# A change to a kernel

A Trainium2 kernel in raw Bass. Each change is traced through the code before it is run; then its result is given, and at the end why.

## The inputs

From the reference program:

~~~python
kernel_name = 'mk_prb_d2_jaxref_r8_741ee9'
~~~

The reference program's inputs, by name, type and shape:

~~~text
L0_attn_x: float32 [4, 1024, 128]
L0_attn_wq: float32 [128, 128]
L0_attn_bq: float32 [128]
L0_attn_wk: float32 [128, 128]
L0_attn_bk: float32 [128]
L0_attn_wv: float32 [128, 128]
L0_attn_bv: float32 [128]
L0_attn_wo: float32 [128, 128]
L0_attn_bo: float32 [128]
L0_ffn_router_w: float32 [7, 128]
L0_ffn_routing_bias: float32 [7]
L0_ffn_sw1: float32 [352, 128]
L0_ffn_sw2: float32 [128, 352]
L0_ffn_sw3: float32 [352, 128]
L0_ffn_ew1: float32 [7, 352, 128]
L0_ffn_ew2: float32 [7, 128, 352]
L0_ffn_ew3: float32 [7, 352, 128]
L1_attn_w_in: float32 [384, 128]
L1_attn_b_in: float32 [384]
L1_attn_w_out: float32 [128, 128]
L1_attn_b_out: float32 [128]
L1_ffn_theta: float32 [128, 128]
L1_ffn_phi: float32 [128, 128]
L1_ffn_theta_noise: float32 [128, 128]
L1_ffn_phi_noise: float32 [128, 128]
~~~

## The kernel

This version passes the check below. Parts that the changes do not touch are left out, as marked.

~~~python
from contextlib import ExitStack
import concourse.bass as bass
import numpy as np
from concourse import mybir
F32 = mybir.dt.float32
BF16 = mybir.dt.bfloat16
I32 = mybir.dt.int32
U32 = mybir.dt.uint32
ALU = mybir.AluOpType
ACT = mybir.ActivationFunctionType
AX = mybir.AxisListType.X
P = 128
B, N, D = 4, 1024, 128
H = 16
HD = D // H
NT = N // P
# ... lines 17 to 19 left out
PER_BATCH = H // GROUP
E, I = 7, 352
NE = E + 1
EPS = 1e-5
VW = HD + 1
CH = NT
CHG = GROUP * CH
PAIRS = [(1, 0), (2, 0), (0, 0), (0, 1), (0, 2), (1, 1)]
PART_ROWS = [[slice(0, 3), slice(3, 6, 2), slice(4, 5)], [slice(2, 5), slice(0, 6, 5), slice(1, 2)]]
SUM_ROW = len(PAIRS) * HD
ROWS = SUM_ROW + 6
SIDES = [slice(0, 64), slice(64, 128)]
SCALE1 = float(1.0 / np.sqrt(HD))
LIMITS = [1296.0, 80.0]
# ... lines 34 to 46 stand in the diff
    return n < HEADS - H and 12 <= s < 124 and s % 5 == 1 or n >= HEADS - GROUP and i >= LAST_PARTS[-1][0]
LAST_GROUP = (H - GROUP) * NT
def tile_at(b, s):
# ... lines 50 to 60 left out
NEWTON, NEWTON_PLACE = 448, 1
# ... lines 62 to 76 left out
class Chain:
    def __init__(self, eng, sem, base=0):
        self.eng, self.sem, self.count = eng, sem, base
    def step(self, instruction):
        instruction.then_inc(self.sem, 1)
        self.count += 1
    def wait(self):
        self.eng.wait_ge(self.sem, self.count)
class Order:
    def __init__(self, full, free, tiles):
        self.full, self.free, self.tiles = full, free, tiles
        self.made, self.turn, self.slot, self.of = [0] * len(full), [0] * len(free), 0, {}
    def again(self):
        new = Order(self.full, self.free, self.tiles)
        new.made, new.turn, new.slot, new.of = list(self.made), list(self.turn), self.slot, dict(self.of)
        return new
    def begin(self, pe, key, slot=None):
        if slot is None:
            slot, self.slot = self.slot, (self.slot + 1) % RING
        if self.turn[slot]:
            pe.wait_ge(self.free[slot], self.turn[slot])
        kind = int(slot == AUX)
        self.made[kind], self.turn[slot] = self.made[kind] + 1, self.turn[slot] + 1
        self.of[key] = (kind, self.made[kind], slot, self.turn[slot])
        return self.tiles[slot]
    def fills(self, key):
        return self.full[self.of[key][0]]
    def filled(self, eng, key):
        kind, made, slot, _ = self.of[key]
        eng.wait_ge(self.full[kind], made)
        return self.tiles[slot]
    def release(self, key):
        return self.free[self.of[key][2]]
    def emptied(self, eng, key):
        _, _, slot, turn = self.of[key]
        eng.wait_ge(self.free[slot], turn)
# ... lines 113 to 116 left out
def build(nc, d):
    with ExitStack() as ctx, ExitStack() as scores_ctx, ExitStack() as room:
        left = lambda n, s, t=F32: ctx.enter_context(nc.sbuf_tensor(n, s, t))
        right = lambda n, s, t=F32: room.enter_context(nc.sbuf_tensor(n, s, t, side="right"))
        sem = lambda n: nc.alloc_semaphore(name=n)
        def packed(pack, alloc):
            out = {}
            for kind, widths in PACKS[pack].items():
                tile, at_col = alloc(f"{pack}_{kind}", [P, sum(widths.values())]), 0
                out[kind] = tile
                for n, width in widths.items():
                    out[n] = tile[:, at_col:at_col + width]
                    at_col += width
# ... lines 130 to 136 stand in the diff
        ones_col, power, bq0s, mcol, top, neg = (columns[:, i:i + 1] for i in range(6))
        stats, mv, rstd = left("stats", [P, NT, 6]), left("mv", [P, NT, 2]), left("rstd", [P, NT])
        stk0 = [left(f"stk0_{i}", [P, 2, N], BF16) for i in range(2)]
        val = [left(f"val{i}", [P, CH, VW]) for i in range(GROUP)]
        ot, rden, attg = left("ot", [P, 256]), left("rden", [P, GROUP, NT]), left("attg", [P, NT, 32])
        den = [left(f"den{i}", [P, GROUP, NT]) for i in range(2)]
        wsum = [left(f"wsum{i}", [P, GROUP, NT]) for i in range(2)]
        zeros = attg[:, :, :].rearrange("p t w -> p (t w)")
        scores = lambda n, s, t=F32: scores_ctx.enter_context(nc.sbuf_tensor(n, s, t))
        S = [scores(f"scores{i}", [P, CH * N]) for i in range(GROUP - 1)]
# ... lines 147 to 162 left out
        early = packed("early", right)
        x0 = [right(f"x0_{i}", [P, NT, D]) for i in range(2)]
        xt0, qf0, kf0 = right("xt0", [P, N]), right("qf0", [P, N]), right("kf0", [P, N])
        qp0, kp0 = right("qp0", [P, 3, N], BF16), right("kp0", [P, 3, N], BF16)
        sq, sk = right("sq", [P, N]), right("sk", [P, N])
# ... lines 168 to 178 stand in the diff
        X[0] = right("X0", [P, NT, D])
        at, att_t = right("at", [P, NT, D]), right("att_t", [P, N])
        late = packed("late", right)
        cs = right("cs", [P, 2 * D])
        V1[0] = right("V0", [P, NT, D])
        mag[0] = right("mag0", [P, NT, D])
        ysh, yro = right("ysh", [P, NT, D]), right("yro", [P, NT, D])
        qp1, kp1 = right("qp1", [P, 3, N], BF16), right("kp1", [P, 3, N], BF16)
        stk1 = [right(f"stk1_{i}", [P, 2, N], BF16) for i in range(GROUP)]
# ... lines 188 to 197 left out
        angles_in, early_in, fixed_in, limit_in, rows_in, cs_stored = (
            sem(n) for n in ("angles_in", "early_in", "fixed_in", "limit_in", "rows_in", "cs_stored"))
        reduced, trig_done, filled_const, ones_made, ones_stored, places_clear, zeroed, scaled = (
            sem(n) for n in ("reduced", "trig_done", "filled_const", "ones_made", "ones_stored", "places_clear",
                             "zeroed", "scaled"))
        dve_steps, held, flag_ready = sem("dve_steps"), sem("held"), sem("flag_ready")
        pool_steps = sem("pool_steps")
        ring_full, aux_full = sem("ring_full"), sem("aux_full")
        ring_free = [sem(f"ring_free{i}") for i in range(RING + 1)]
        x_in, x_half = [sem(f"x_in{i}") for i in range(2)], sem("x_half")
        xg_stored = [sem(f"xg_stored{i}") for i in range(2)]
        var_ready, std_ready, xn_ready = (sem(n) for n in ("var_ready", "std_ready", "xn_ready"))
        sq_ready, q_split, k_split, sump_ready = (
            sem(n) for n in ("sq_ready", "q_split", "k_split", "sump_ready"))
        root_first, gram_half, turn_half, q_heads, q_rest, k_heads, squares, sum_heads = (
            sem(n) for n in ("root_first", "gram_half", "turn_half", "q_heads", "q_rest", "k_heads", "squares",
                             "sum_heads"))
        q_half, k_half, sum_half = (sem(n) for n in ("q_half", "k_half", "sum_half"))
        first_rows, first_sums, ang_steps = (sem(n) for n in ("first_rows", "first_sums", "ang_steps"))
        half_rooted = sem("half_rooted")
        newton_steps, newton_done = sem("newton_steps"), sem("newton_done")
        q_stored, k_stored, sum_stored, v_stored = (
            sem(n) for n in ("q_stored", "k_stored", "sum_stored", "v_stored"))
        stk_in = [sem(f"stk_in{i}") for i in range(2)]
        val_in = [sem(f"val_in{i}") for i in range(GROUP)]
        root_done, exp_done, pv_done, ot_ready, turned, rden_ready, att_ready, att_out = (
            sem(n) for n in ("root_done", "exp_done", "pv_done", "ot_ready", "turned", "rden_ready", "att_ready",
# ... lines 225 to 232 stand in the diff
            sem("b_" + n) for n in ("shared_added", "routed_added", "var", "std", "xn"))
        q_split1, k_split1, q_stored1, k_stored1, v1_out, mixed, mag_half = (
            sem("b_" + n) for n in ("q_split", "k_split", "q_stored", "k_stored", "v", "mixed", "mag_half"))
        zeroed1, exp1_done, summed, inv_done, w_done, weighed = (
            sem("a1_" + n) for n in ("zeroed", "exp", "summed", "inv", "w", "weighed"))
        stk1_in = [sem(f"stk1_in{i}") for i in range(GROUP)]
        mag_root, mag_added, f_added, out_done = (sem("f_" + n) for n in ("mag_root", "mag_added", "added", "out"))
        g_in, g_s, g_copied, g_root, g_max, g_exp, g_turn, g_pt, g_pv, g_rd, g_att, g_out, g_slot = (
            sem("g_" + n) for n in ("in", "s", "copied", "root", "max", "exp", "turn", "pt", "pv", "rd", "att",
                                    "out", "slot"))
        g1_in, g1_s, g1_max, g1_neg, g1_exp, g1_free = (
            sem("g1_" + n) for n in ("in", "s", "max", "neg", "exp", "free"))
# ... lines 245 to 258 left out
        def store_stack(sp, layer, side, parts, b, done, lo=0, hi=P):
# ... lines 260 to 265 left out
        def store_sums(sp, b, done, lo=0, hi=H):
# ... lines 267 to 308 left out
        def pe_turn0(pe, o, b):
# ... lines 310 to 315 left out
            mm.then_inc(ring_full, 1)
        def pe_project0(pe, o, b, name):
# ... lines 318 to 321 left out
            mm.then_inc(ring_full, 1)
        def pe_value0(pe, o, b):
# ... lines 324 to 327 left out
            mm.then_inc(ring_full, 1)
        def pe_route0(pe, o, b):
# ... lines 330 to 333 left out
            mm.then_inc(ring_full, 1)
        def pe_sums0(pe, o, b):
# ... lines 336 to 346 left out
            mm.then_inc(ring_full, 1)
# ... lines 348 to 452 left out
        def dve_first_q(dve, o):
# ... lines 454 to 458 left out
            nc.vector.scalar_tensor_tensor(out=qf0[:, HALVES[1]], in0=tile[:, HALVES[1]], scalar=bq0s,
                                           in1=qp0[:, 0, HALVES[1]], op0=ALU.add, op1=ALU.subtract
                                           ).then_inc(o.release(("q0", 0)), 1)
        def dve_first(dve, o, chain):
# ... lines 463 to 470 left out
            nc.vector.scalar_tensor_tensor(out=kf0[:], in0=tile, scalar=early["bk0"], in1=kp0[:, 0, :],
                                           op0=ALU.add, op1=ALU.subtract).then_inc(o.release(("k0", 0)), 1)
            tile = o.filled(dve, ("sums0", 0))
            for i, cols in enumerate(HALVES):
                dve.wait_ge(sum_heads, i + 1)
                rest = nc.vector.tensor_tensor(sums[:, cols], tile[0:64, cols], sump[:, 0, cols], ALU.subtract)
            rest.then_inc(o.release(("sums0", 0)), 1)
# ... lines 478 to 490 left out
        def load_sums0(eng, n, side, slot, done):
            eng.dma_start(stk0[slot][side.start + SUM_ROW:side.start + ROWS], d["sums0"][n]).then_inc(done, 16)
# ... lines 493 to 502 left out
        def pe_scores0(pe, o, group, place, j):
# ... lines 504 to 510 left out
            mm.then_inc(ring_full, 1)
# ... lines 512 to 532 left out
        def dve_keep_distances(dve, o, group, place, j):
            tile = o.filled(dve, ("qk", group, place, j))
            if group:
                dve.wait_ge(pv_done, CHG * (group - 1) + place * CH + j + 1)
# ... lines 537 to 539 left out
            nc.vector.tensor_scalar(S[place][:, j * N:(j + 1) * N], tile, 1e-12, None,
                                    ALU.max).then_inc(o.release(("qk", group, place, j)), 1)
        def dve_take_out(dve, group, place):
            dve.wait_ge(pv_done, CHG * group + (place + 1) * CH)
            nc.vector.tensor_copy(ot[:], pvb[place % 2][:, 0:256]).then_inc(ot_ready, 1)
        def dve_divide(dve, group, place):
# ... lines 546 to 551 left out
            nc.vector.tensor_tensor(attg[:, :, place * HD:(place + 1) * HD], t[:, :, 0:HD],
                                    bcast(rden[:, place, :], 2, HD), ALU.mult).then_inc(att_ready, 1)
# ... lines 554 to 556 left out
                dst = d["att0"][group].rearrange("(c t p) w -> t p c w", c=4, t=2)[t]
                pool.dma_start(dst, attg[:, 4 * t:4 * t + 4, :]).then_inc(att_out, 16)
        def by_newton(group, place):
            return group in NEWTON_ROUNDS and place == NEWTON_PLACE
        def pool_roots(pool, o, chain, group):
            o.emptied(pool, ("qk", group, NEWTON_PLACE, 0))
            y, h = root_y[:], root_h[:]
            for i in range(2):
                x = S[NEWTON_PLACE][:, i * NEWTON:(i + 1) * NEWTON]
                chain.step(nc.gpsimd.tensor_scalar(y.bitcast(I32), x.bitcast(I32), -0.5, NEWTON_BITS, ALU.mult, ALU.add))
                chain.wait()
                for _ in range(3):
                    chain.step(nc.gpsimd.tensor_tensor(h, x, y, ALU.mult))
                    chain.wait()
                    chain.step(nc.gpsimd.tensor_tensor(h, h, y, ALU.mult))
                    chain.wait()
                    chain.step(nc.gpsimd.tensor_scalar(h, h, -0.5, 1.5, ALU.mult, ALU.add))
                    chain.wait()
                    chain.step(nc.gpsimd.tensor_tensor(y, y, h, ALU.mult))
# ... lines 576 to 599 left out
        def act_first_exp(act):
            half = S[0][:, CH // 2 * N:CH * N]
            act.wait_ge(root_done, 1)
            nc.scalar.activation(half, half, ACT.Exp, scale=-1.0).then_inc(exp_done, 1)
# ... lines 604 to 609 left out
        def act_exp0(act, group, place):
# ... lines 611 to 613 left out
            nc.scalar.activation(S[place][:], S[place][:], ACT.Exp, scale=-1.0).then_inc(exp_done, 1)
        def clear_places(sp):
            sp.wait_ge(filled_const, 1)
            for lo, hi in CLEARS:
                sp.dma_start(d["xg"][(SHARED + lo) * P:(SHARED + hi) * P, :]
# ... lines 619 to 629 stand in the diff
        cnt, ranks, run = part(P, TOK, E), part(P, TOK, E), [part(P, TOK, E) for _ in range(2)]
# ... lines 631 to 637 stand in the diff
                sp.dma_start(tile, d[name]).then_inc(router_in, 16)
        def act_odds(act):
            act.wait_ge(clipped, 1)
            nc.scalar.activation(pr, LG[:, :, :], ACT.Exp, scale=-1.0).then_inc(odds_ready, 1)
        def pe_rank(pe, o):
            tile = o.begin(pe, ("rank", 0))
            pe.wait_ge(router_in, 64)
            pe.wait_ge(chosen, 1)
            one_hot = LG[:, :, :].rearrange("p t e -> p (t e)")
            nc.tensor.matmul(tile[:, 0:TOK * E], tri, one_hot, start=True, stop=True)
            nc.tensor.matmul(tile[:, 512:512 + TOK * E], all_ones, one_hot, start=True, stop=True).then_inc(ring_full, 1)
        def dve_clip(dve, o):
            o.emptied(dve, ("route0", B - 1))
            nc.vector.tensor_scalar(LG[:, :, :], LG[:, :, :], -50.0, 50.0, ALU.max, ALU.min).then_inc(clipped, 1)
        def dve_choose(dve, chain):
# ... lines 653 to 672 left out
            nc.vector.tensor_tensor(LG[:, :, :], pr, bcast(inv, 2, E), ALU.is_equal).then_inc(chosen, 1)
# ... lines 674 to 690 left out
        def dve_keep_ranks(dve, o):
# ... lines 692 to 695 left out
            nc.vector.tensor_copy(run[0], counts).then_inc(o.release(("rank", 0)), 1)
        def pool_place(pool, o, chain):
# ... lines 698 to 716 left out
            width = TOK // 2
# ... lines 718 to 748 left out
            nc.gpsimd.tensor_copy(expert[:, SHARED:TILES], ex).then_inc(routed, 1)
        def load_own_tokens(sp):
            sp.dma_start(tokens.rearrange("p (t c) -> p t c", c=D), rows_of("xg", 0, B * N)).then_inc(tok_in, 16)
        def pool_scatter(pool, part):
            if part == 0:
                pool.wait_ge(tok_in, 16)
                pool.wait_ge(routed, 1)
                pool.wait_ge(places_clear, 16 * len(CLEARS))
            for t in range(4 * part, 4 * part + 4):
                pool.indirect_dma_start(
                    out=d["xg"][:, :], out_offset=bass.IndirectOffsetOnAxis(ap=pos[:, t:t + 1], axis=0),
                    in_=tokens[:, t * D:(t + 1) * D], in_offset=None).then_inc(placed, 16)
# ... lines 761 to 770 stand in the diff
            if results > 0:
                sp.wait_ge(y_stored, 16 * results)
            if v >= ROUTED_JOBS:
                sp.wait_ge(placed, 16 * TOK)
# ... lines 775 to 823 stand in the diff
            nc.vector.tensor_copy(xjt[:], tile[:, 0:JOBS * P]).then_inc(o.release(("tokens", v)), 1)
# ... lines 825 to 848 stand in the diff
            nc.vector.tensor_copy(yj[:, :, :], tile[:, 0:JOBS * P].rearrange("p (j c) -> p j c", c=D)
                                  ).then_inc(o.release(("down", v)), 1)
        def pool_store_jobs(pool, o, v):
            o.emptied(pool, ("down", v))
            first = (v - FIRST_JOBS) * JOBS
            pool.dma_start(d["yg"][first * P:(first + JOBS) * P, :].rearrange("(j p) c -> p j c", p=P),
                           yj[:, :, :]).then_inc(y_stored, 16)
        Y_ALL = 16 * (LAST_JOBS - FIRST_JOBS + 1)
# ... lines 857 to 872 left out
        def pool_gather(pool, b):
            if b:
                pool.wait_ge(k_split1, b)
            for t in range(b * NT, (b + 1) * NT):
                pool.indirect_dma_start(
                    out=yro[:, t - b * NT, :], out_offset=None, in_=d["yg"][:, :],
                    in_offset=bass.IndirectOffsetOnAxis(ap=pos[:, t:t + 1], axis=0)).then_inc(yro_in, 16)
# ... lines 880 to 888 left out
        def dve_keep_att(dve, o, b):
            tile = o.filled(dve, ("aturn", b))
            nc.vector.tensor_copy(att_t[:], tile).then_inc(o.release(("aturn", b)), 1)
# ... lines 892 to 909 left out
        def dve_add_att(dve, o, b):
            tile = o.filled(dve, ("awo", b))
            dve.wait_ge(X_in, 16 * (b + 1))
            nc.vector.tensor_tensor(X[b][:, :, :], X[b][:, :, :], tile.rearrange("p (t c) -> p t c", c=D), ALU.add
                                    ).then_inc(o.release(("awo", b)), 1)
# ... lines 915 to 936 left out
        def dve_normalise1(dve, o, b, t):
# ... lines 938 to 940 left out
            nc.vector.tensor_scalar(xn1[:, t, :], X[b][:, t, :], mv[:, t, 0:1], rstd[:, t:t + 1],
                                    ALU.subtract, ALU.mult).then_inc(xn1_ready, 1)
# ... lines 943 to 951 left out
        def dve_keep_turned1(dve, o, b):
            tile = o.filled(dve, ("turn1", b))
            nc.vector.tensor_copy(xt1[:], tile).then_inc(o.release(("turn1", b)), 1)
# ... lines 955 to 963 left out
        def dve_keep_q1(dve, o, b):
            tile = o.filled(dve, ("q1", b))
            nc.vector.tensor_scalar(qf1, tile, late["bq1"], None, ALU.add).then_inc(o.release(("q1", b)), 1)
# ... lines 967 to 970 left out
        def dve_keep_k1(dve, o, b):
            tile = o.filled(dve, ("k1", b))
            nc.vector.tensor_scalar(kf1, tile, late["bk1"], None, ALU.add).then_inc(o.release(("k1", b)), 1)
# ... lines 974 to 1067 left out
        def dve_weigh(dve, u, part, number, sums_ready, count):
            side, b, blocks = u % 2, u // PER_BATCH, slice(*part)
# ... lines 1070 to 1138 left out
        def dve_add_last(dve, o, number):
# ... lines 1140 to 1142 left out
            nc.vector.tensor_tensor(tokens_of, tokens_of, tile[:, 0:(hi - lo) * P].rearrange("p (t c) -> p t c", c=D),
                                    ALU.add).then_inc(o.release(("fwo", B - 1, number)), 1)
        def store_last(sp, number):
            lo, hi = ((B - 1) * N + t * P for t in LAST_PARTS[number])
            sp.dma_start(d["out"][lo:hi, :].rearrange("(t p) c -> p t c", p=P),
                         X[B - 1][:, slice(*LAST_PARTS[number]), :]).then_inc(out_done, 16)
# ... lines 1149 to 1162 left out
        def general0(eng, which):
# ... lines 1164 to 1167 left out
            with eng.Fori(0, GROUPS) as u:
                with eng.Fori(0, GROUP) as h:
# ... lines 1170 to 1186 left out
                    for i in range(NT) if which in ("pe", "act", "dve") else ():
# ... lines 1188 to 1206 left out
                        if which == "dve":
# ... lines 1208 to 1219 left out
                            nc.vector.tensor_scalar(attg[:, i, 0:HD], pvb[0][:, 0:HD], rden[:, 0, 0:1], None,
                                                    ALU.mult).then_inc(g_att, 1)
                        if which == "act":
# ... lines 1223 to 1225 left out
                            nc.scalar.activation(S[0][:, 0:N], S[0][:, 0:N], ACT.Exp, bias=mcol,
                                                 scale=-1.0).then_inc(g_exp, 1)
        def general1(eng, which, u):
            for h in range(GROUP):
# ... lines 1230 to 1235 left out
                for i in range(NT):
# ... lines 1237 to 1243 left out
                    if which == "dve":
# ... lines 1245 to 1247 left out
                        nc.vector.tensor_scalar(neg, top, -SCALE1, None, ALU.mult).then_inc(g1_neg, 1)
                        eng.wait_ge(g1_exp, k + 1)
                    if which == "act":
                        eng.wait_ge(g1_neg, k + 1)
                        if h == 0 and i == 0 and u >= 2:
                            eng.wait_ge(weighed, u - 1)
                        nc.scalar.activation(ring[0][:], ring[0][:], ACT.Exp, scale=SCALE1, bias=neg,
# ... lines 1255 to 1261 stand in the diff
        LAST_OUT_AT, LAST_TURN_AT, LAST_DIVIDE_AT = 10, 14, 13
        FTURN_AT, ATURN_AT, AWO_AT, FWO_AT = 10, 18, 26, 36
# ... lines 1264 to 1314 left out
        def _(pe):
# ... lines 1316 to 1325 left out
            nc.tensor.matmul(tile[:, 512:516], limit["heads"], sizes[:], start=True, stop=True).then_inc(ring_full, 1)
# ... lines 1327 to 1337 left out
            def general(pe):
# ... lines 1339 to 1347 left out
                    pe_sums0(pe, o, b)
                o.all_free(pe)
# ... lines 1350 to 1363 stand in the diff
                    pe_prepare1(pe, o, b)
                o.all_free(pe)
# ... lines 1366 to 1369 left out
                    at_once(pe_turn_end(pe, o, b, None))
                    at_once(pe_project_end(pe, o, b, None))
# ... lines 1372 to 1378 stand in the diff
                            pe_values0(pe, r - 1, place, j)
                            if j == 3 and place:
                                pe_turn_out0(pe, r - 1, place - 1)
# ... lines 1382 to 1394 stand in the diff
                        pe_turn0(pe, o, r + 1)
                        for name in "qk":
# ... lines 1397 to 1411 stand in the diff
                        at_once(pe_turn_att(pe, o, 0, None))
                        at_once(pe_project_att(pe, o, 0, None))
# ... lines 1414 to 1491 left out
        def _(sp):
# ... lines 1493 to 1501 left out
            def general(sp):
# ... lines 1503 to 1524 left out
                sp.wait_ge(places_clear, 16 * len(CLEARS))
                general0(sp, "sp")
# ... lines 1527 to 1535 stand in the diff
                for b in range(B):
                    load_residual(sp, b)
# ... lines 1538 to 1548 left out
            def fast(sp):
# ... lines 1550 to 1556 left out
                for r in range(GROUPS):
                    for place in range(GROUP):
# ... lines 1559 to 1562 left out
                        if r:
                            sp.wait_ge(pv_done, CHG * (r - 1) + (place + 1) * CH)
# ... lines 1565 to 1568 left out
                        if place == 1 and r == 0:
                            sp.wait_ge(v_stored, 16)
                            for first in range(GROUP):
                                load_values(sp, first, first)
                            store_tokens(sp, 0)
                        if place == 2 and r == 0:
                            clear_places(sp)
                        if place == 0 and 1 <= r < B:
# ... lines 1577 to 1583 stand in the diff
                                load_tokens(sp, o, r + 2)
                        if place == 2 and 1 <= r < B:
                            store_prepared_sums(sp, r)
                            if r == FIRST_JOBS:
                                wait_prepared(sp, B - 1)
                                for stored in xg_stored:
                                    sp.wait_ge(stored, 16 * B // 2)
                                load_router(sp)
                                load_shared_weights(sp)
                                load_jobs(sp, o, r, r - 1 - FIRST_JOBS)
                                load_own_tokens(sp)
                        if place == 1:
                            if FIRST_JOBS < r <= LAST_JOBS:
                                load_jobs(sp, o, r, r - 1 - FIRST_JOBS)
                            if r == LAST_JOBS + 1:
                                o.emptied(sp, ("up", LAST_JOBS, JOBS - 1))
# ... lines 1600 to 1605 stand in the diff
                sp.wait_ge(zeroed1, GROUP)
                store_prepared_q1(sp, 0)
# ... lines 1608 to 1611 left out
                for n in range(HEADS - GROUP):
                    b, h = divmod(n, H)
                    if h == 0 and b + 1 < B:
                        if b == 0:
                            sp.wait_ge(pv_done, CHG * GROUPS)
# ... lines 1617 to 1678 left out
        def _(pool):
# ... lines 1680 to 1700 left out
            def general(pool):
# ... lines 1702 to 1715 left out
                pool.wait_ge(y_stored, Y_ALL)
# ... lines 1717 to 1783 left out
        def _(dve):
# ... lines 1785 to 1787 left out
            nc.vector.memset(zeros, 0.0).then_inc(filled_const, 1)
# ... lines 1789 to 1803 left out
            nc.vector.tensor_scalar(bq0s, early["bq0"], -2.0, None, ALU.mult).then_inc(scaled, 1)
# ... lines 1805 to 1811 left out
            nc.vector.tensor_copy(masked[:], tile[:, 0:4 * P]).then_inc(first_order.release(("gram", 0)), 1)
# ... lines 1813 to 1832 left out
            nc.vector.tensor_reduce(counted_in[:], tile[0:1, 512:516], axis=AX, op=ALU.add
                                    ).then_inc(first_order.release(("count", 0)), 1)
# ... lines 1835 to 1872 left out
            def general(dve):
# ... lines 1874 to 1885 left out
                    pass
                dve_keep_ranks(dve, o)
# ... lines 1888 to 1895 stand in the diff
                    dve_keep_att(dve, o, b)
                    dve_add_att(dve, o, b)
# ... lines 1898 to 1904 left out
            def fast(dve):
                o, chain = fast_order, Chain(dve, dve_steps, done)
                for r in range(GROUPS):
# ... lines 1908 to 1920 left out
                    if r < B - 1:
                        project0(o, r + 1)
                        if r == 1:
# ... lines 1924 to 1932 stand in the diff
                        dve_keep_down(dve, o, r - 1)
                    if FIRST_JOBS <= r <= LAST_JOBS:
# ... lines 1935 to 2003 left out
def kernel(L0_attn_x, L0_attn_wq, L0_attn_bq, L0_attn_wk, L0_attn_bk, L0_attn_wv, L0_attn_bv,
# ... lines 2005 to 2010 left out
    w_in = np.asarray(L1_attn_w_in).reshape(H, 3, HD, D)
    b_in = np.asarray(L1_attn_b_in).reshape(H, 3, HD)
    w1 = np.concatenate([np.asarray(L0_ffn_sw1)[None], np.asarray(L0_ffn_ew1)])
# ... lines 2014 to 2022 stand in the diff
        blk[r, 32 + r // HD] = 1.0
    arrays = {
        "x": np.asarray(L0_attn_x).reshape(B * N, D),
        "wq0": np.asarray(L0_attn_wq).T, "wk0": np.asarray(L0_attn_wk).T,
        "wv0": np.asarray(L0_attn_wv).T, "wo0": np.asarray(L0_attn_wo).T,
        "bq0": np.asarray(L0_attn_bq)[:, None], "bk0": np.asarray(L0_attn_bk)[:, None],
        "bv0": np.asarray(L0_attn_bv)[None], "bo0": np.asarray(L0_attn_bo)[None],
        "rw": np.asarray(L0_ffn_router_w).T, "rb": np.asarray(L0_ffn_routing_bias)[None],
        "w13": w13, "w2": w2c,
# ... lines 2032 to 2065 left out
~~~

## The check

Each version is built for the chip and then run in the instruction-level simulator with its race detector on. The run must end, and the outputs must be finite and agree with the reference within bounds. A version can fail by a data race, a semaphore race, a deadlock, NaN or inf, wrong values, a read of memory that it has not written, or a refusal by the build. The simulator fills memory that was never written with NaN and refuses most reads of bytes that still belong to an earlier tile.

## Change 1, to the kernel above

~~~diff
--- before.py
+++ after.py
@@ -34,13 +34,17 @@
 GRAM = D + 16.0
 JOBS = 7
 SHARED = B * NT
-PAIRS_OF_JOBS = (JOBS + 1) // 2
+UNIT_CHUNKS = [0, P, I - P]
 FIRST_JOBS, LAST_JOBS = 3, 12
 TILES = JOBS * (LAST_JOBS - FIRST_JOBS + 1)
 PLACES = TILES - SHARED
 assert PLACES >= SHARED + E - 1
 CLEARS = [(0, 20), (20, PLACES)]
 ROUTED_JOBS = FIRST_JOBS + SHARED // JOBS
+def slot_of(v, j):
+    return j if (v - FIRST_JOBS) * JOBS + j >= SHARED else 0
+def routed_before(v):
+    return max(0, (v - FIRST_JOBS) * JOBS - SHARED)
 LAST_PARTS = [(0, 4), (4, 6), (6, 8)]
 def sum_by_act(n, i):
     s = n % H * NT + i
@@ -130,7 +134,7 @@
             return out
         fixed = packed("fixed", left)
         ident = fixed["ident"]
-        LG, odds, WT = left("LG", [P, B * NT, E]), left("odds", [P, B * NT, E]), left("WT", [P, B * NT, 2])
+        LG, WT = left("LG", [P, B * NT, E]), left("WT", [P, B * NT, 2])
         pos, expert = left("pos", [P, B * NT], U32), left("expert", [1, TILES], I32)
         flag, within, counted_in = left("flag", [1, 1], I32), left("within", [P, 4]), left("counted_in", [1, 1])
         columns = left("columns", [P, 6])
@@ -168,11 +172,9 @@
         sums, sump = right("sums", [64, N]), right("sump", [64, 3, N], BF16)
         vt = right("vt", [P, H, NT, VW])
         room.close()
-        w13, w2 = right("w13", [P, NE, 2, I]), right("w2", [P, NE, 3, D])
+        w13, w2 = right("w13", [P, JOBS, 2, I]), right("w2", [P, JOBS, 3, D])
         xj, xjt = right("xj", [P, JOBS, D]), right("xjt", [P, JOBS * P])
-        gate = right("gate", [P, JOBS, I])
-        ht = right("ht", [P, JOBS, 3 * P])
-        h1 = ht[:, :, 0:I]
+        gate, h1 = right("gate", [P, JOBS, 3 * P]), right("h1", [P, JOBS, 3 * P])
         yj = xj
         root_y, root_h = right("root_y", [P, NEWTON]), right("root_h", [P, NEWTON])
         room.close()
@@ -225,8 +227,8 @@
                              "att_out"))
         router_in, clipped, odds_ready, chosen, routed, tok_in, placed = (
             sem("r_" + n) for n in ("router_in", "clipped", "odds_ready", "chosen", "routed", "tok_in", "placed"))
-        w_in, w_rest, xj_in, h1_done, gate_done, tanh_done, part_done, hid_done, y_out, y_stored = (
-            sem("j_" + n) for n in ("w_in", "w_rest", "xj_in", "h1_done", "gate_done", "tanh_done", "part_done",
+        w_in, up_in, down_in, xj_in, h1_done, gate_done, tanh_done, part_done, hid_done, y_out, y_stored = (
+            sem("j_" + n) for n in ("w_in", "up_in", "down_in", "xj_in", "h1_done", "gate_done", "tanh_done", "part_done",
                                     "hid_done", "y_out", "y_stored"))
         late_in, X_in, at_in, ysh_in, yro_in = (sem("b_" + n) for n in ("late_in", "X_in", "at_in", "ysh_in", "yro_in"))
         shared_added, routed_added, var1, std1, xn1_ready = (
@@ -619,11 +621,11 @@
                              .rearrange("(p a t) c -> p a (t c)", p=P, t=2), bcast(zeros, 1, (hi - lo) // 2)
                              ).then_inc(places_clear, 16)
         TOK = B * NT
-        r_room = w2[:, 1:NE, :, :].rearrange("p e k c -> p (e k c)")
+        r_room = w2[:, 1:JOBS, :, :].rearrange("p e k c -> p (e k c)")
         r_end = [0]
         def part(rows, *shape):
             begin, r_end[0] = r_end[0], r_end[0] + int(np.prod(shape))
-            assert r_end[0] <= (NE - 1) * 3 * D
+            assert r_end[0] <= (JOBS - 1) * 3 * D
             piece = r_room[0:rows, begin:r_end[0]]
             return piece if len(shape) == 1 else piece.rearrange("p (a b) -> p a b", b=shape[1])
         tri, all_ones, marks, slots = part(P, P), part(P, P), part(P, TOK), part(1, PLACES)
@@ -631,7 +633,7 @@
         past_mark, ends, bases = part(P, E, TOK), part(P, E), part(P, E)
         past, ex = part(1, PLACES, E), part(1, PLACES)
         best, inv = part(P, TOK), part(P, TOK)
-        pr = odds[:, :, :]
+        pr = LG[:, :, :]
         tokens = w13[:, :, :, :].rearrange("p e a i -> p (e a i)")[:, 2 * I:2 * I + SHARED * D]
         def load_router(sp):
             for tile, name in ((tri, "tri"), (all_ones, "all_ones"), (marks, "marks"), (slots, "slots")):
@@ -761,10 +763,28 @@
         def load_shared_weights(sp):
             sp.dma_start(w13[:, 0:1, :, :], d["w13"][0:1].rearrange("e c a i -> c e a i")).then_inc(w_in, 16)
             sp.dma_start(w2[:, 0:1, :, :], d["w2"][0:1].rearrange("e p k c -> p e k c")).then_inc(w_in, 16)
-        def load_other_weights(sp):
-            sp.wait_ge(placed, 16 * TOK)
-            sp.dma_start(w13[:, 1:NE, :, :], d["w13"][1:NE].rearrange("e c a i -> c e a i")).then_inc(w_rest, 16)
-            sp.dma_start(w2[:, 1:NE, :, :], d["w2"][1:NE].rearrange("e p k c -> p e k c")).then_inc(w_rest, 16)
+        def expert_of(sp, v, j):
+            tile = (v - FIRST_JOBS) * JOBS + j
+            return sp.value_load(expert[0:1, tile:tile + 1], min_val=0, max_val=E)
+        def load_up_weights(sp, o, v, jobs):
+            if v == ROUTED_JOBS:
+                sp.wait_ge(routed, 1)
+                sp.wait_ge(placed, 16 * TOK)
+            else:
+                o.filled(sp, ("up", v - 1, JOBS - 1))
+            for j in jobs:
+                if slot_of(v, j) == j:
+                    sp.dma_start(w13[:, j:j + 1, :, :], d["w13"][bass.ds(expert_of(sp, v, j), 1)]
+                                 .rearrange("e c a i -> c e a i")).then_inc(up_in, 16)
+        def load_down_weights(sp, o, v, jobs):
+            if v == ROUTED_JOBS:
+                sp.wait_ge(routed, 1)
+            else:
+                o.filled(sp, ("down", v - 1))
+            for j in jobs:
+                if slot_of(v, j) == j:
+                    sp.dma_start(w2[:, j:j + 1, :, :], d["w2"][bass.ds(expert_of(sp, v, j), 1)]
+                                 .rearrange("e p k c -> p e k c")).then_inc(down_in, 16)
         def load_jobs(sp, o, v, results):
             if v > FIRST_JOBS:
                 o.emptied(sp, ("tokens", v - 1))
@@ -775,49 +795,35 @@
             first = (v - FIRST_JOBS) * JOBS
             sp.dma_start(xj[:, :, :], d["xg"][first * P:(first + JOBS) * P, :].rearrange("(j p) c -> p j c", p=P)
                          ).then_inc(xj_in, 16)
-        def expert_of(pe, v, j):
-            tile = (v - FIRST_JOBS) * JOBS + j
-            if tile < SHARED:
-                return 0
-            return pe.value_load(expert[0:1, tile:tile + 1], min_val=0, max_val=E)
-        def weights_of(tile, e, *rest):
-            return tile[:, bass.ds(e, 1)] if not isinstance(e, int) else tile[:, e:e + 1]
         def pe_tokens(pe, o, v):
             tile = o.begin(pe, ("tokens", v))
             pe.wait_ge(xj_in, 16 * (v - FIRST_JOBS + 1))
             for j in range(JOBS):
                 mm = nc.tensor.transpose(tile[:, j * P:(j + 1) * P], xj[:, j, :], ident)
             mm.then_inc(ring_full, 1)
-        def pe_up(pe, o, v, e):
+        def pe_up(pe, o, v):
             o.emptied(pe, ("tokens", v))
             if v == FIRST_JOBS:
                 pe.wait_ge(w_in, 32)
-            if v == ROUTED_JOBS:
-                pe.wait_ge(w_rest, 32)
+            if v >= ROUTED_JOBS:
+                pe.wait_ge(up_in, 16 * routed_before(v + 1))
             for j in range(JOBS):
                 tile = o.begin(pe, ("up", v, j))
                 for side in range(2):
-                    mm = nc.tensor.matmul(tile[:, side * 512:side * 512 + I], xjt[:, j * P:(j + 1) * P],
-                                          weights_of(w13, e[j])[:, :, side, :].rearrange("p o i -> p (o i)"),
-                                          start=True, stop=True)
+                    for c, first in enumerate(UNIT_CHUNKS):
+                        at_col = side * 512 + c * P
+                        mm = nc.tensor.matmul(tile[:, at_col:at_col + P], w13[:, slot_of(v, j), side, first:first + P],
+                                              xjt[:, j * P:(j + 1) * P], start=True, stop=True)
                 mm.then_inc(ring_full, 1)
-        def pe_hidden(pe, o, v, i):
+        def pe_down(pe, o, v):
+            tile = o.begin(pe, ("down", v))
             pe.wait_ge(hid_done, v - FIRST_JOBS + 1)
-            tile = o.begin(pe, ("hidden", v, i))
-            for j in range(2 * i, min(2 * i + 2, JOBS)):
-                for c in range(3):
-                    at_col, width = (j % 2) * 512 + c * P, min(P, I - c * P)
-                    mm = nc.tensor.transpose(tile[0:width, at_col:at_col + P], gate[:, j, c * P:c * P + width], ident)
-            mm.then_inc(ring_full, 1)
-        def pe_down(pe, o, v, e):
-            tile = o.begin(pe, ("down", v))
-            o.emptied(pe, ("hidden", v, PAIRS_OF_JOBS - 1))
+            if v >= ROUTED_JOBS:
+                pe.wait_ge(down_in, 16 * routed_before(v + 1))
             for j in range(JOBS):
                 for c in range(3):
-                    width = min(P, I - c * P)
-                    mm = nc.tensor.matmul(tile[:, j * P:(j + 1) * P], ht[0:width, j, c * P:(c + 1) * P],
-                                          weights_of(w2, e[j])[0:width, :, c, :].rearrange("p o n -> p (o n)"),
-                                          start=(c == 0), stop=(c == 2))
+                    mm = nc.tensor.matmul(tile[:, j * P:(j + 1) * P], gate[:, j, c * P:(c + 1) * P],
+                                          w2[:, slot_of(v, j), c, :], start=(c == 0), stop=(c == 2))
             mm.then_inc(ring_full, 1)
         def dve_keep_tokens(dve, o, v):
             tile = o.filled(dve, ("tokens", v))
@@ -825,24 +831,19 @@
         def dve_keep_up(dve, o, v):
             for j in range(JOBS):
                 tile = o.filled(dve, ("up", v, j))
-                nc.vector.tensor_copy(h1[:, j, :], tile[:, 0:I]).then_inc(h1_done, 1)
+                nc.vector.tensor_copy(h1[:, j, :], tile[:, 0:3 * P]).then_inc(h1_done, 1)
                 dve.wait_ge(h1_done, JOBS * (v - FIRST_JOBS) + j + 1)
-                nc.vector.tensor_tensor(gate[:, j, :], h1[:, j, :], tile[:, 512:512 + I],
+                nc.vector.tensor_tensor(gate[:, j, :], h1[:, j, :], tile[:, 512:512 + 3 * P],
                                         ALU.mult).then_inc(o.release(("up", v, j)), 1)
         def act_tanh(act, o, v):
             o.emptied(act, ("up", v, JOBS - 1))
-            nc.scalar.activation(h1, h1, ACT.Tanh, scale=0.5).then_inc(tanh_done, 1)
+            nc.scalar.activation(h1[:, :, :], h1[:, :, :], ACT.Tanh, scale=0.5).then_inc(tanh_done, 1)
         def pool_hidden(pool, v):
             n = v - FIRST_JOBS + 1
             pool.wait_ge(tanh_done, n)
-            nc.gpsimd.tensor_tensor(h1, h1, gate[:, :, :], ALU.mult).then_inc(part_done, 1)
+            nc.gpsimd.tensor_scalar(h1[:, :, :], h1[:, :, :], 1.0, 1.0, ALU.add, ALU.mult).then_inc(part_done, 1)
             pool.wait_ge(part_done, n)
-            nc.gpsimd.tensor_tensor(gate[:, :, :], gate[:, :, :], h1, ALU.add).then_inc(hid_done, 1)
-        def dve_keep_hidden(dve, o, v, i):
-            tile = o.filled(dve, ("hidden", v, i))
-            pair = slice(2 * i, min(2 * i + 2, JOBS))
-            nc.vector.tensor_copy(ht[:, pair, :], tile.rearrange("p (j w) -> p j w", w=512)[:, 0:pair.stop - pair.start, 0:3 * P]
-                                  ).then_inc(o.release(("hidden", v, i)), 1)
+            nc.gpsimd.tensor_tensor(gate[:, :, :], gate[:, :, :], h1[:, :, :], ALU.mult).then_inc(hid_done, 1)
         def dve_keep_down(dve, o, v):
             tile = o.filled(dve, ("down", v))
             dve.wait_ge(y_stored, 16 * (v - FIRST_JOBS))
@@ -1255,7 +1256,7 @@
                                              accum_out=den[u % 2][:, h, i:i + 1]).then_inc(g1_exp, 1)
             if which == "dve":
                 dve_weigh(eng, u, (0, NT), u + 1, g1_exp, GROUP * NT * (u + 1))
-        SUMS_AT, EXPERTS_AT = {1: CHG - 1, 2: 8, 3: 8}, 8
+        SUMS_AT = {1: CHG - 1, 2: 8, 3: 8}
         CHOOSE_ROUND, PLACE_ROUND = FIRST_JOBS, FIRST_JOBS + 1
         ATT1_ROUND, ADD1_ROUND, TURN1_ROUND = LAST_JOBS + 1, LAST_JOBS + 2, GROUPS - 1
         LAST_VALUES_AT = [3, 3, 4, 5, 6, 8, 9, 10]
@@ -1350,14 +1351,10 @@
                 general0(pe, "pe")
                 pe.wait_ge(g_att, NT * HEADS + 1)
                 pe_rank(pe, o)
-                pe.wait_ge(routed, 1)
                 for v in range(FIRST_JOBS, LAST_JOBS + 1):
-                    e = [expert_of(pe, v, j) for j in range(JOBS)]
                     pe_tokens(pe, o, v)
-                    pe_up(pe, o, v, e)
-                    for i in range(PAIRS_OF_JOBS):
-                        pe_hidden(pe, o, v, i)
-                    pe_down(pe, o, v, e)
+                    pe_up(pe, o, v)
+                    pe_down(pe, o, v)
                 for b in range(B):
                     at_once(pe_turn_att(pe, o, b, None))
                     at_once(pe_project_att(pe, o, b, None))
@@ -1372,7 +1369,6 @@
             def fast(pe):
                 o = fast_order
                 for r in range(GROUPS):
-                    e_up, e_down = [], []
                     for s in range(CHG):
                         place, j = divmod(s, CH)
                         if r:
@@ -1382,13 +1378,6 @@
                         pe_scores0(pe, o, r, place, j)
                         if 1 <= r < B and s == SUMS_AT[r]:
                             pe_sums0(pe, o, r)
-                        if EXPERTS_AT <= s < EXPERTS_AT + 2 * JOBS:
-                            if s == EXPERTS_AT and r == ROUTED_JOBS:
-                                pe.wait_ge(routed, 1)
-                            if s % 2 == 0 and FIRST_JOBS <= r <= LAST_JOBS:
-                                e_up.append(expert_of(pe, r, len(e_up)))
-                            if s % 2 == 1 and FIRST_JOBS < r <= LAST_JOBS + 1:
-                                e_down.append(expert_of(pe, r - 1, len(e_down)))
                     if r:
                         pe_turn_out0(pe, r - 1, GROUP - 1)
                     if r < B - 1:
@@ -1397,15 +1386,12 @@
                             pe_project0(pe, o, r + 1, name)
                         pe_value0(pe, o, r + 1)
                         pe_route0(pe, o, r + 1)
-                    if FIRST_JOBS < r <= LAST_JOBS + 1:
-                        for i in range(PAIRS_OF_JOBS):
-                            pe_hidden(pe, o, r - 1, i)
                     if FIRST_JOBS <= r <= LAST_JOBS:
                         pe_tokens(pe, o, r)
                     if FIRST_JOBS < r <= LAST_JOBS + 1:
-                        pe_down(pe, o, r - 1, e_down)
+                        pe_down(pe, o, r - 1)
                     if FIRST_JOBS <= r <= LAST_JOBS:
-                        pe_up(pe, o, r, e_up)
+                        pe_up(pe, o, r)
                     if r == CHOOSE_ROUND:
                         pe_rank(pe, o)
                     if r == ATT1_ROUND:
@@ -1527,9 +1513,11 @@
                 load_shared_weights(sp)
                 load_router(sp)
                 load_own_tokens(sp)
-                load_other_weights(sp)
                 for v in range(FIRST_JOBS, LAST_JOBS + 1):
                     load_jobs(sp, o, v, v - FIRST_JOBS)
+                    if v >= ROUTED_JOBS:
+                        load_up_weights(sp, o, v, range(JOBS))
+                        load_down_weights(sp, o, v, range(JOBS))
                 sp.wait_ge(y_stored, Y_ALL)
                 sp.wait_ge(g_out, 16 * HEADS)
                 load_late(sp)
@@ -1577,7 +1565,8 @@
                             store_prepared_q(sp, r)
                             store_prepared(sp, o, r)
                         if place == GROUP - 1 and r == ROUTED_JOBS - 1:
-                            load_other_weights(sp)
+                            load_up_weights(sp, o, ROUTED_JOBS, range(JOBS))
+                            load_down_weights(sp, o, ROUTED_JOBS, range(JOBS))
                         if place == 2 and r < B - 1:
                             store_tokens(sp, r + 1)
                             if r + 2 < B:
@@ -1600,6 +1589,12 @@
                                 load_late(sp)
                                 load_residual(sp, 0)
                                 load_attention(sp, 0)
+                        if ROUTED_JOBS < r <= LAST_JOBS + 1:
+                            jobs = range(2 * place, min(2 * place + 2, JOBS))
+                            if r <= LAST_JOBS:
+                                load_up_weights(sp, o, r, jobs)
+                            if r > ROUTED_JOBS + 1:
+                                load_down_weights(sp, o, r - 1, jobs)
                             if r == ADD1_ROUND:
                                 sp.wait_ge(y_stored, Y_ALL)
                                 load_shared(sp, 0)
@@ -1888,8 +1883,6 @@
                 for v in range(FIRST_JOBS, LAST_JOBS + 1):
                     dve_keep_tokens(dve, o, v)
                     dve_keep_up(dve, o, v)
-                    for i in range(PAIRS_OF_JOBS):
-                        dve_keep_hidden(dve, o, v, i)
                     dve_keep_down(dve, o, v)
                 dve.wait_ge(y_stored, Y_ALL)
                 for b in range(B):
@@ -1924,9 +1917,6 @@
                             measure0(chain, 3)
                         if r == B - 2:
                             dve_clip(dve, o)
-                    if FIRST_JOBS < r <= LAST_JOBS + 1:
-                        for i in range(PAIRS_OF_JOBS):
-                            dve_keep_hidden(dve, o, r - 1, i)
                     if FIRST_JOBS <= r <= LAST_JOBS:
                         dve_keep_tokens(dve, o, r)
                     if FIRST_JOBS < r <= LAST_JOBS + 1:
@@ -2014,9 +2004,11 @@
     w3 = np.concatenate([np.asarray(L0_ffn_sw3)[None], np.asarray(L0_ffn_ew3)])
     w2 = np.concatenate([np.asarray(L0_ffn_sw2)[None], np.asarray(L0_ffn_ew2)])
     w13 = np.stack([w1, w3], axis=1).transpose(0, 3, 1, 2)
-    w2c = np.zeros((NE, 3 * P, D), np.float32)
-    w2c[:, :I] = w2.transpose(0, 2, 1)
-    w2c = w2c.reshape(NE, 3, P, D).transpose(0, 2, 1, 3)
+    w2c = np.zeros((NE, P, 3, D), np.float32)
+    w2_rows, seen = w2.transpose(0, 2, 1), 0
+    for c, first in enumerate(UNIT_CHUNKS):
+        w2c[:, seen - first:, c] = w2_rows[:, seen:first + P]
+        seen = first + P
     blk = np.zeros((P, 64), np.float32)
     for r in range(P):
         blk[r, r // HD] = 0.25
~~~

### Trace

1. Inventory in diff order.
   - Constants: `PAIRS_OF_JOBS` goes; `UNIT_CHUNKS` = [0, 128, 224], `slot_of` and `routed_before` arrive.
   - SBUF: `odds` goes. `w13` and `w2` get 7 slots instead of 8. `ht` goes, `h1` is its own tile, and `gate` is 384 wide.
   - Semaphores: `w_rest` becomes `up_in` and `down_in`.
   - Router: `r_room` is cut from the smaller `w2`; `pr` aliases `LG`.
   - SP: `load_other_weights` becomes per-tile `load_up_weights` and `load_down_weights`; `expert_of` reads its register on SP.
   - PE: `pe_up` gives transposed hidden units, `pe_hidden` goes, `pe_down` reads `gate`.
   - DVE, ACT, Pool: copies are 384 wide, `dve_keep_hidden` goes, Pool forms (tanh+1) times gate.
   - General paths and the fast PE, SP and DVE loops follow. The SP hunk inserts a block before `if r == ADD1_ROUND`. The host repacks `w2c`.

2. Space. Before: 8·704·4 + 8·384·4 + 7·352·4 + 7·384·4 = 55424 bytes. After: 19712 + 10752 + 10752 + 10752 = 51968. This shrinks, and `odds` goes too. Router pieces: 128+128+32+38 = 326, four of 224 give 1222, then 224+7+7 = 1460, 266+38 = 1764, and 64 more = 1828. The limit is 6·384 = 2304. `tokens` ends at 704+4096 = 4800 of 4928. All fit.

3. Do the overlapping chunks count units twice? Chunk 1 holds units 128..255 and chunk 2 holds 224..351. On the host, c=0 fills rows 0..127 and c=1 fills 128..255. For c=2, `seen` is 256 and `first` is 224, so rows 32..127 get units 256..351 and rows 0..31 stay zero. Units 224..255 count once, and the duplicated values are finite. The values are right.

4. Matmul shapes. Up: stationary [128 channels, 128 units], moving [128 channels, 128 tokens], output [units, tokens] at columns `side*512 + c*P`, ending at 384 of each bank. Each has `start=True, stop=True`; the Trainium skill's PSUM page says a first matmul clears only the written bits of the bank, not data, so earlier chunks survive. Down: `gate` [units, tokens] against `w2` [units, D], with three accumulating matmuls finished before the next j starts. Seven jobs use 896 columns and none crosses column 512. Legal and correct.

5. Can `gate` be overwritten while PE reads it? DVE round r runs `dve_keep_tokens(r)`, `dve_keep_down(r-1)`, `dve_keep_up(r)`. The middle one has `tile = o.filled(dve, ("down", v))`, which follows PE's last read of `gate`. PE issues tokens(r), down(r-1), up(r), the same order. For `h1`, Pool's `hid_done` precedes the down matmuls, so the same wait covers it. Pool's arithmetic is (tanh+1)·gate, equal to the old gate + tanh·gate, with `part_done` between its two instructions.

6. Weight counts. `ROUTED_JOBS` = 3 + 32//7 = 7. Round 7 holds tiles 28..34: j=0..3 use slot 0, j=4..6 own slots. `routed_before(8)` = 3, so the wait is 48 with three DMAs issued. For v=8, tiles 35..41 make seven DMAs and the wait is 160 = 16·10. For v=12, `routed_before(13)` = 38, total 608, and 3+5·7 = 38 DMAs. Both semaphores agree, each wait asking for everything issued so far.

7. Are the overwrites ordered? Up v=7 waits `routed` and `placed` at 512, so `tokens` is free; down v=7 follows it on SP after `routed`. Later ups wait for `("up", v-1, JOBS-1)` filled and later downs for `("down", v-1)` filled. In round 9 SP waits down(7), which PE made at the end of round 8, and loads down(8), needed at the end of round 9. In round 13 it loads down(12). No cycle here. `expert` entries from 32 on are written before `routed`, which SP has waited for before any `value_load`.

8. `pr` as `LG`: the exp runs in place, and the final `is_equal` overwrites its own input elementwise. Whether lines 653 to 690 need the old logits beside `pr`, or `pr` after the one-hot, is left out and stays open.

9. The inserted SP block has an indentation worth reading. Before, the context was
   `if place == 1:` with three inner tests: the `load_jobs` one, `if r == LAST_JOBS + 1:` and `if r == ADD1_ROUND:`. Now
   `if ROUTED_JOBS < r <= LAST_JOBS + 1:` stands at the level of `if place == 1:`, between the second and third tests. Which block owns `if r == ADD1_ROUND:` now? It is an unchanged line at the depth of `jobs = range(...)`, so it belongs to the new block.

10. Numbers: `LAST_JOBS` = 12, so the new block runs for r = 8..13. `ADD1_ROUND` = `LAST_JOBS + 2` = 14. At r=13 the inner test is false; at r=14 the outer test is false. Hence `sp.wait_ge(y_stored, Y_ALL)` and `load_shared(sp, 0)` are never emitted in `fast`. Before, they ran once, at r=14, place 1.

11. Who needs it? `load_shared` fills `ysh` for batch 0 and, by the names, raises `ysh_in`; its body and the consumer are in left-out lines. The layer-1 add of the shared result for batch 0 has to wait for `ysh_in` to reach 16. Could a later batch's load stand in? Those belong to the head loop after the rounds, beyond `sp.wait_ge(zeroed1, GROUP)` and `store_prepared_q1(sp, 0)`, and the latter needs batch 0's layer-1 projection, which needs the missing sum. So SP waits on products of batch 0 while the adder waits on SP. Even with a substitute, four batches would have only three increments, and the final wait for 64 could not be met.

12. A side place: `load_late` in round 13 writes over the old job room while down(12) weights are still arriving in `w2`. `X0`, `at` and `att_t` take 12288 bytes of the 19712 that `w13` covers; the width of `late` is not printed, so whether it reaches `w2` is open. The general path keeps its own calls and is unaffected by step 9.

13. Weighing. The re-laid expert arithmetic, the slot counts and the overwrite waits hold. The lost `load_shared(sp, 0)` is certain in the fast path on every schedule, and it takes the `ysh_in` increment with it. The open points of steps 8 and 12 are only possible. The forecast is a run that stops in round 14 or soon after, with the shared-add waiting for ever and the other engines behind it.

Verdict before the run: it deadlocks (chance of passing: 4 in 100).

### Result

The version failed with a data race.

~~~text
RaceCondition: Single-core race (core 0)
WRITE(w2) without proper synchronization with prior op READ(w2) which is PE instruction #1609, but this WRITE is only synchronized with PE instructions through #1587. The current op is SDMA packets on HWDGE queue of SP (qSPDynamicHW) engines 0,1,2,3,4,5,6,7,8,9,10,11,12,13,14,15 (#222 on engine 0).
Prior Instruction I-5397 :  PE Matmult out=[dt.float32@ring1_set+512:[[1024, 128], [1, 128]]] in=[dt.float32@w2_set:[[2688, 128], [1, 128]], dt.float32@gate_set+1536:[[2688, 128], [1, 128]]] start_tensor_calc=True stop_tensor_calc=False tile_size=(128, 128) tile_position=(0, 0) 
Current Instruction I-12336 :  SP DMACopy out=[dt.float32@w2_set:[[2688, 128], [1, 384]], R64[SP_bcreg0_lo:SP_bcreg0_hi]] in=[dt.float32@in_w2_set:R[SP_tmp_12334][[384, 128], [1, 384]], R64[SP_bcreg0_lo:SP_bcreg0_hi]] queue=qSPDynamicHW mode=Copy oob_is_err=True cce_op=AluOpType.bypass single_packet=False ant_dge_precooked=True  update:S[j_down_in]+=16
~~~

## Trying a fix

The current op is SP's dynamic copy into `w2` at offset 0, slot 0. PE #1609 reads that slot with `gate` at 1536 = 4·384, job 4 of a shared round, and SP is ordered only through #1587. `slot_of` returns 0 both for a shared tile and for routed job 0. For v=7, j=0 the tile is 28 < 32, yet `slot_of(v, j) == j` gives 0 == 0. So round 6 also issues j=0: four copies per semaphore where `routed_before(8)` is 3. Step 6 counted three. The added test in `load_down_weights` set this off; `load_up_weights` has the same slip. A repair must load only tiles from `SHARED` on, which mends overwrite and count; a longer wait would leave the count wrong. Steps 9 and 10 are right: the `ADD1_ROUND` call needs its old block back.

~~~diff
--- before.py
+++ after.py
@@ -774,5 +774,5 @@
                 o.filled(sp, ("up", v - 1, JOBS - 1))
             for j in jobs:
-                if slot_of(v, j) == j:
+                if (v - FIRST_JOBS) * JOBS + j >= SHARED:
                     sp.dma_start(w13[:, j:j + 1, :, :], d["w13"][bass.ds(expert_of(sp, v, j), 1)]
                                  .rearrange("e c a i -> c e a i")).then_inc(up_in, 16)
@@ -783,5 +783,5 @@
                 o.filled(sp, ("down", v - 1))
             for j in jobs:
-                if slot_of(v, j) == j:
+                if (v - FIRST_JOBS) * JOBS + j >= SHARED:
                     sp.dma_start(w2[:, j:j + 1, :, :], d["w2"][bass.ds(expert_of(sp, v, j), 1)]
                                  .rearrange("e p k c -> p e k c")).then_inc(down_in, 16)
@@ -1590,4 +1590,7 @@
                                 load_residual(sp, 0)
                                 load_attention(sp, 0)
+                            if r == ADD1_ROUND:
+                                sp.wait_ge(y_stored, Y_ALL)
+                                load_shared(sp, 0)
                         if ROUTED_JOBS < r <= LAST_JOBS + 1:
                             jobs = range(2 * place, min(2 * place + 2, JOBS))
@@ -1596,7 +1599,4 @@
                             if r > ROUTED_JOBS + 1:
                                 load_down_weights(sp, o, r - 1, jobs)
-                            if r == ADD1_ROUND:
-                                sp.wait_ge(y_stored, Y_ALL)
-                                load_shared(sp, 0)
                 sp.wait_ge(zeroed1, GROUP)
                 store_prepared_q1(sp, 0)
~~~

Version 7 now loads only slots 4, 5 and 6, so slot 0 stays the shared expert until version 8, whose loads wait for the last reads. The counts become 3, 10 and so on to 38, as PE asks. `load_shared(sp, 0)` runs again in round 14 at place 1. Space is unchanged. What remains open is the unprinted width of `late` over `w2` in round 13, and the left-out router lines that share `LG`. Both are likely sound. Chance of passing: 77 in 100.

The patched version failed with a data race.

~~~text
RaceCondition: Single-core race (core 0)
WRITE(stk1_3) without proper synchronization with prior op READ(root_y) which is Pool instruction #417, but this WRITE is only synchronized with Pool instructions through #416.
Prior Instruction I-18112 :  PL TensorTensor wait:S[newton_steps]>=189 out=[dt.float32@scores1_set+448:[[8192, 128], [1, 448]]] in=[dt.float32@scores1_set+448:[[8192, 128], [1, 448]], dt.float32@root_y_set:[[448, 128], [1, 448]]] op=AluOpType.mult  update:S[newton_done]++1
Current Instruction I-18146 :  PL Memset out=[dt.float32@stk1_3_set:[[1024, 128], [1, 1024]]] mode=Const constant=0  update:S[a1_zeroed]++1
~~~

### A second try, on top of the first

The first fault is gone; a layout fault it hid now shows. Pool's memset of `stk1_3` meets Pool #417, which reads `root_y` and raises `newton_done`; `newton_steps` orders Pool only through #416. Both tiles share room. Before the change `root_y` began at 22528+12288+3584+3584+9856+10752 = 62592 bytes. It now begins at 19712+10752+3584+3584+10752+10752 = 59136, 3456 lower. `stk1_3` covers 54272 to 58368 plus the width of `late`, likely ending between the two starts. Step 2 left out `xj` and `xjt` and took shrinking for safe. The smaller `w13` and `w2` line set it off. A repair can keep the root tiles clear of `stk1_3`; the memset and final multiply stand in left-out lines, so 864 floats of spacing restore the old start.

~~~diff
--- before.py
+++ after.py
@@ -177,4 +177,5 @@
         gate, h1 = right("gate", [P, JOBS, 3 * P]), right("h1", [P, JOBS, 3 * P])
         yj = xj
+        right("root_gap", [P, 864])
         root_y, root_h = right("root_y", [P, NEWTON]), right("root_h", [P, NEWTON])
         room.close()
~~~

The gap puts `root_y` and `root_h` exactly where the passing version had them, 62592 to 66176, so `stk1_3` should miss `root_y` again. The right side returns to its former total in this phase, and `odds` is still gone from the left, so space should suffice. The remaining risk is another later tile that now lies over `h1`, `gate` or `w2` with a missing wait, or wrong values from the shared `LG`; the run already came past the expert rounds. Chance of passing: 83 in 100.

The patched version passed the check.

The pass confirms both repairs together; the patched version was not run on a chip. It cures the slot-0 write and its count, and the gap takes `root_y` off `stk1_3`. The gap gives up the 3456 bytes saved there. The `ADD1_ROUND` move was not tested alone. The width of `late` was a guess.

## Why change 1 failed

First fault. A write needs order after the earlier reads of its bytes, as the first message says. The v = 7 loaders wait for `routed` and `placed`, and neither orders them after the last of the shared jobs' reads of slot 0. The old `load_other_weights` wrote only `w2[:, 1:NE]`, which protected it. By the Trainium skill's DMA page, increments of DMAs in flight together mix, so with a copy more than the count PE could use a routed slot before it has landed. A chip is exposed to that; whether tile 28's weights differ from the shared ones is not printed. Not run.

Second fault. Two tiles on the same bytes need an order from the last use of one to the first write of the other, also within Pool's queue, by the second message. Before the change the root tiles likely began beyond the end of `stk1_3`, so no order was needed. A smaller layout moved them down onto it.

The trace in hindsight. Step 6 read the slots rightly ("j=0..3 use slot 0, j=4..6 own slots") but went wrong at "the wait is 48 with three DMAs issued", and so at "3+5·7 = 38 DMAs" and "each wait asking for everything issued so far". The guard was never evaluated at j = 0. Four DMAs are issued at v = 7, 11 up to v = 8 against a wait for 10, and 39 in all against 38.

Step 7 checked `tokens` and the slots of later rounds, but never asked which PE instructions still read slot 0 when the v = 7 loads start. Step 13 repeated both errors with "the slot counts and the overwrite waits hold".

Step 2 asked only whether everything fits. Its totals leave out `xj` and `xjt`, and it did not ask which later tiles the moved ones now cover.

Steps 9 and 10 read the indentation correctly: `load_shared(sp, 0)` is never emitted in `fast`. The patched version puts the call back. The race stopped the first run, so the hang of step 11 was never seen. The open points of steps 8 and 12 raised no failure in the patched version.

To carry over. When a guard compares an index with a mapping that has a default value, evaluate it at the index equal to that default. Then recount the DMAs against the wait, and look for readers of the default slot. When tiles shrink, recompute where each tile after them starts and which later tiles share those bytes.
